# A change to a kernel

A Trainium2 kernel in raw Bass. Each change is traced through the code before it is run; then its result is given, and at the end why.

## The inputs

From the reference program:

~~~python
kernel_name = 'mk_seq_postln_d2_jaxref_r8_e1b290'
~~~

The reference program's inputs, by name, type and shape:

~~~text
L0_attn_x: float32 [2, 1024, 128]
L0_attn_w_qkv: float32 [384, 128]
L0_attn_b_qkv: float32 [384]
L0_attn_w_out: float32 [128, 128]
L0_attn_b_out: float32 [128]
L0_ffn_Wqkv: float32 [6, 128, 3072]
L0_ffn_q_scale: float32 [6, 64]
L0_ffn_k_scale: float32 [6, 64]
L0_ffn_Wo: float32 [6, 1024, 128]
L0_ffn_ln_g: float32 [6, 128]
L0_ffn_ln_b: float32 [6, 128]
L0_ffn_W1: float32 [6, 128, 682]
L0_ffn_b1: float32 [6, 682]
L0_ffn_W2: float32 [6, 341, 128]
L0_ffn_b2: float32 [6, 128]
L1_attn_bind_key: float32 [128]
L1_attn_unbind_key: float32 [128]
L1_attn_gate: float32 [1]
L1_attn_decay: float32 []
L1_ffn_router_w: float32 [8, 128]
L1_ffn_wg: float32 [8, 128, 512]
L1_ffn_wu: float32 [8, 128, 512]
L1_ffn_wd: float32 [8, 512, 128]
~~~

## The kernel

This version passes the check below. Parts that the changes do not touch are left out, as marked.

~~~python
import concourse.bass as bass
from concourse import mybir
from contextlib import ExitStack
import numpy as np
F32, BF16, I32 = mybir.dt.float32, mybir.dt.bfloat16, mybir.dt.int32
ALU, AF, AX = mybir.AluOpType, mybir.ActivationFunctionType, mybir.AxisListType
P = 128
B, SEQ, D = 2, 1024, 128
TB = SEQ // P
TILES = B * TB
DEPTH, HEADS, DH, WINDOW = 6, 16, 64, 32
INNER = HEADS * DH
FF = int(D * 4 * 2 / 3)
QK_SCALE = 8.0
EPS = 1e-5
MASKED = -float(2 ** 120)
NEWTON = 10
AH, AD = 16, 8
PARTS = 3
# ... lines 20 to 191 stand in the diff
    NQ = len(QUADS)
    NT = NQ * GH
    NS = GH * TB
    LEAD, MAX_AT, OUT_AT = NS + 12, 2, 21
    SLOTS_G, RING = 4, 8
    KROWS = STACK + PARTS
    ctx = ExitStack()
# ... lines 199 to 208 stand in the diff
        NP = sb("max_parts", [P, PARTS * NS], BF16)
        MT = sb("max_rows", [PARTS * NS, P], BF16)
        PTr = [sb(f"probs_by_key{r}", [P, 512]) for r in range(RING)]
        Vs = [sb(f"v_group{r}", [P, TB, GH, 32]) for r in range(2)]
        OS = sb("out_rows", [P, SEQ])
        den = sb("denominator", [P, 2, TB * GH])
# ... lines 215 to 221 stand in the diff
        s_ready = sem("s_ready")
        s_free = sem("s_free")
        parts_done = sem("parts_done")
        rows_out = sem("rows_out")
        rows_in = sem("rows_in")
        v_copied = sem("v_copied")
        st_ready = sem("st_ready")
        exp_done = sem("exp_done")
        pv_done = sem("pv_done")
        biased = sem("residual_biased")
        o_kept = sem("o_kept")
        den_done = sem("den_done")
        block = ctx.enter_context(nc.Block())
        def ge(eng, sm, value):
            if value >= 1:
                eng.wait_ge(sm, value)
# ... lines 238 to 243 left out
        def output_at(g):
            it = g + 2
            return first_of(it) + (OUT_AT + 2 if it < GROUPS else 1 if it == GROUPS else 0)
# ... lines 247 to 258 stand in the diff
                    sp.dma_start(KS[r][b * n:(b + 1) * n, :, :], key[b * AD:b * AD + n]).then_inc(stacks[r], 16)
            def load_maxima(g):
                sp.wait_ge(s_free, maxima_at(g) + 1)
# ... lines 262 to 280 stand in the diff
                if u == 0:
                    pe.wait_ge(stacks[r], 16 * NLD * (g // SLOTS_G + 1))
                ge(pe, s_free, at - 1)
# ... lines 284 to 289 left out
            def turn_maxima(g):
# ... lines 291 to 293 left out
                pe.transpose(S[at % 2][0:PARTS * NS, 0:P // 2].bitcast(BF16), NP[:, :], identb[:, :]).then_inc(s_ready, 1)
            def turn_output(g):
# ... lines 296 to 298 left out
                for t in range(TB):
                    mm = pe.transpose(S[at % 2][:, t * P:(t + 1) * P], OS[:, t * P:(t + 1) * P], ident[:, :])
                mm.then_inc(s_ready, 1)
# ... lines 302 to 307 stand in the diff
                mm = pe.matmul(ST[n % 2][:, 0:q1 - q0], KS[r][0:KROWS, h, kt * P:(kt + 1) * P], QS[r][0:KROWS, h, q0:q1],
                               start=True, stop=True, skip_group_check=True)
                if q0 == kt * P:
                    mm = pe.matmul(ST[n % 2][:, 0:P], identb[:, :], cm[:, 1, :], start=False, stop=True, skip_group_check=True)
                mm.then_inc(st_ready, 1)
            def values(q):
                g, (kt, q0, q1) = q // NQ, QUADS[q % NQ]
                qc = q0 // 512
                if q % NQ == 0:
                    pe.wait_ge(v_copied, g + 1)
# ... lines 318 to 320 left out
                pe.wait_ge(exp_done, GH * q + GH)
                for h in range(GH):
                    mm = pe.matmul(OT[qc][32 * h:32 * h + 32, q0 - 512 * qc:q1 - 512 * qc], Vs[g % 2][:, kt, h, :],
# ... lines 324 to 335 stand in the diff
                        chunk(n)
                        if n % GH == 1 and n > GH:
                            values((n - GH - 1) // GH)
                    done = chunks_by(it, u)
                    if it == GROUPS + 1 and done == GROUPS * NT and chunks_by(it, u - 1) < done:
                        values(GROUPS * NQ - 1)
                    if 2 <= it and u == OUT_AT:
# ... lines 343 to 348 stand in the diff
                act.activation(OS[:, 512 * qc:512 * qc + 512], OT[qc][:, :], AF.Copy).then_inc(o_kept, 1)
            for n in range(GROUPS * NT):
                kt, q0, q1 = QUADS[n % NT // GH]
                ge(act, pv_done, n // GH - 1 if n >= RING else 0)
                act.wait_ge(st_ready, n + 1)
                act.activation(PTr[n % RING][:, 0:q1 - q0], ST[n % 2][:, 0:q1 - q0], AF.Exp, scale=float(AD) ** -0.5).then_inc(exp_done, 1)
                if n % NT == 7 * GH + 3:
                    keep_output(n // NT, 0)
                if n % NT == GH + 3 and n > NT:
                    keep_output(n // NT - 1, 1)
# ... lines 359 to 366 stand in the diff
                if u == 0:
                    ge(dve, parts_done, 4 * g)
                c = u // TB * TB + TURNS[u % TB]
                dve.tensor_reduce(NM[:, c:c + 1], S[at % 2][:, 0:(TURNS[u % TB] + 1) * P], AX.X, ALU.max, negate=True).then_inc(s_free, 1)
            def split_maxima(g):
# ... lines 372 to 377 left out
                dve.tensor_tensor(NL[:, :], NM[:, :], NP[:, 0:NS], ALU.subtract).then_inc(parts_done, 1)
# ... lines 379 to 381 left out
                dve.tensor_tensor(NP[:, 2 * NS:3 * NS], NL[:, :], NP[:, NS:2 * NS], ALU.subtract).then_inc(parts_done, 1)
# ... lines 383 to 387 left out
            def divide(g):
# ... lines 389 to 398 left out
                r0, c0 = (g // 4) * TB, (g % 4) * (GH * AD)
                dve.tensor_tensor(O[:, r0:r0 + TB, c0:c0 + GH * AD].rearrange("p t (h d) -> p t h d", h=GH), o4[:, :, :, 0:AD],
                                  dn[1].unsqueeze(3).broadcast_to([P, TB, GH, AD]), ALU.mult).then_inc(s_free, 1)
            for it in range(GROUPS + 2):
# ... lines 403 to 410 left out
                        divide(it - 2)
                if it < GROUPS:
                    split_maxima(it)
# ... lines 414 to 437 stand in the diff
    CT = TILES // CH
    ctx = ExitStack()
    with ctx:
        def sb(name, shape, dt=F32):
            return ctx.enter_context(nc.sbuf_tensor(name, shape, dt))
        def sem(name):
            return ctx.enter_context(nc.semaphore(name))
        woT = sb("wo_turned", [P, D])
        OT = sb("o_turned", [P, TILES, P])
        Z, squares = (sb(n, [P, TILES, D]) for n in ("summed_a", "squares_a"))
        negm, sq, ve, rstd, half = (sb(n, [P, TILES]) for n in (
            "negative_mean_a", "square_sum_a", "var_eps_a", "rstd_a", "root_power_a"))
        bank = [ctx.enter_context(nc.psum_tensor(f"pR{r}", [P, 512], F32)) for r in range(8)]
        w_ready, w_kept, t_ready, t_kept, y_ready = (sem(n) for n in ("w_ready", "w_kept", "t_ready", "t_kept", "y_ready"))
        added, reduced, centred, squared, eps_done, half_set, rooted, normed = (sem(n) for n in (
            "added", "reduced", "centred", "squared", "eps_done", "half_set", "rooted", "normed"))
        block = ctx.enter_context(nc.Block())
# ... lines 455 to 457 left out
        def _(sp):
            for n in range(CH):
                sp.wait_ge(normed, CT * (n + 1))
                sp.dma_start(w["aside"][:, chunk(n), :], X[:, chunk(n), :]).then_inc(env["aside_stored"], 16)
        @block.tensor
        def _(pe):
            def turn(n):
                for j in range(CT):
                    mm = pe.transpose(bank[n][:, j * P:(j + 1) * P], O[:, CT * n + j, :], ident[:, :])
                mm.then_inc(t_ready, 1)
            def project(n):
                pe.wait_ge(t_kept, n + 1)
# ... lines 470 to 476 stand in the diff
            pe.wait_ge(w_kept, 1)
            project(0)
            turn(2)
# ... lines 480 to 484 left out
        def _(act):
            def keep(n):
                act.wait_ge(t_ready, n + 1)
                act.activation(OT[:, chunk(n), :], bank[n][:, :].rearrange("p (t n) -> p t n", t=CT), AF.Copy).then_inc(t_kept, 1)
            def square(n):
                act.wait_ge(centred, n + 1)
                for t in range(CT * n, CT * n + CT):
                    act.activation(squares[:, t, :], Z[:, t, :], AF.Square, bias=negm[:, t:t + 1], accum_out=sq[:, t:t + 1])\
                        .then_inc(squared, 1)
# ... lines 494 to 503 left out
        def _(pool):
            pool.memset(half[:, :], -0.5).then_inc(half_set, 1)
            pool.wait_ge(half_set, 1)
            for n in range(CH):
                pool.wait_ge(eps_done, n + 1)
                pool.tensor_tensor(rstd[:, chunk(n)], ve[:, chunk(n)], half[:, chunk(n)], ALU.pow).then_inc(rooted, 1)
        @block.vector
        def _(dve):
# ... lines 512 to 541 left out
def xpos_tables():
    half = np.arange(0, DH, 2, dtype=np.float32)
# ... lines 544 to 548 left out
    scale = np.power(base[None, :], power[:, None])
# ... lines 550 to 567 left out
LN_AT = SC_AT + 4 * DH
LAYER_COLUMNS = LN_AT + 3
# ... lines 570 to 572 left out
    for j, (src, h) in enumerate((("q_scale", 0), ("q_scale", 1), ("k_scale", 0), ("k_scale", 1))):
# ... lines 574 to 590 left out
    for k, src in enumerate(("ln_g", "ln_b", "b2")):
        sp.dma_start(W[:, LN_AT + k:LN_AT + k + 1], w[src][l, :].rearrange("(p a) -> p a", a=1)).then_inc(done, 16)
def window_layers(nc, env, w):
# ... lines 594 to 596 left out
    X, ident, identb = env["X"], env["ident"], env["identb"]
    NW = 4 + 1 + 1 + 6 + 2 + 6 + 3
    ctx = ExitStack()
    with ctx:
        def sb(name, shape, dt=F32):
            return ctx.enter_context(nc.sbuf_tensor(name, shape, dt))
        held = []
        def sem(name):
            held.append(nc.alloc_semaphore(name=f"w_{name}"))
            return held[-1]
        def sems(name, n):
            return [sem(f"{name}{k}") for k in range(n)]
        def banks(name):
            return [ctx.enter_context(nc.psum_tensor(f"{name}{r}", [P, 512], F32)) for r in range(2)]
        W = [env["W0"], sb("layer_weights1", [P, LAYER_COLUMNS])]
# ... lines 612 to 626 left out
        Vs = [sb(f"v_shifted{r}", [P, INNER]) for r in range(3)]
# ... lines 628 to 636 left out
        rstd = sb("ln_rstd", [P, 2])
# ... lines 638 to 645 left out
        x_turned, xT_ready, out_turned, out_kept = sem("x_turned"), sem("xT_ready"), sem("out_turned"), sem("out_kept")
        q_ready, squared, rotated, sumsq_done, added, scaled = (sems(n, 4) for n in (
            "q_ready", "squared", "rotated", "sumsq_done", "added", "scaled"))
        v_ready, v_kept, v_shifted = sems("v_ready", 2), sems("v_kept", 2), sems("v_shifted", 3)
# ... lines 650 to 658 left out
        block = ctx.enter_context(nc.Block())
# ... lines 660 to 669 left out
        def ge(eng, sm, value):
            if value > 0:
                eng.wait_ge(sm, value)
# ... lines 673 to 682 left out
        def _(sp):
            load_layer(sp, w, W[1], 1, w_loaded[1])
            sp.wait_ge(zeroed, 1)
            for s in range(STEPS):
                if s % TILES == 8 and s > TILES:
                    sp.wait_ge(x2_done, s // TILES * PB)
                    load_layer(sp, w, W[(s // TILES + 1) % 2], s // TILES + 1, w_loaded[(s // TILES + 1) % 2]) if s // TILES + 1 < DEPTH else None
                r = s % 3
                for v in range(2):
                    sp.wait_ge(v_kept[v], s + 1)
                    ge(sp, o_ready[v], s - 2)
                sp.dma_start(Vs[r][32:P, :], Vn[r][0:P - 32, :]).then_inc(v_shifted[r], 16)
                if s > 0:
                    sp.dma_start(Vs[r][0:32, :], Vn[(s - 1) % 3][P - 32:P, :]).then_inc(v_shifted[r], 16)
# ... lines 697 to 881 left out
        def _(pe):
            for n, bank in enumerate((A[0], A[1], C[0], C[1])):
                for j in range(4):
                    mm = pe.transpose(bank[:, j * P:(j + 1) * P], X[:, 4 * n + j, :], ident[:, :])
                mm.then_inc(x_turned, 1)
            pe.wait_ge(xT_ready, 4)
            pe.wait_ge(const_loaded, 32)
            pe.wait_ge(zeroed, 7)
            for r in range(PAIRS + 5):
                pe_body(pe, r)
            for n, bank in enumerate((A[0], A[1], C[0], C[1])):
                pe.wait_ge(x2_done, PAIRS - PB + 2 * n + 2)
                for j in range(4):
                    mm = pe.transpose(bank[:, j * P:(j + 1) * P], cols(X0f, STEPS - TILES + 4 * n + j), ident[:, :])
                mm.then_inc(out_turned, 1)
# ... lines 897 to 1206 left out
        def _(dve):
            dve.memset(qT[:, :, :, :, :], 0.0).then_inc(zeroed, 1)
            dve.memset(KT[:, :, 0:32], 0.0).then_inc(zeroed, 1)
            dve.memset(Vs[0][0:32, :], 0.0).then_inc(zeroed, 1)
            for t in (X0f, X1f):
                v = t[64:128, :].rearrange("p (b n) -> p b n", b=B)[:, :, 0:1]
                dve.memset(v, 0.0).then_inc(zeroed, 1)
            dve.memset(mhalf[:, :], -0.5).then_inc(zeroed, 1)
            dve.memset(magic[:, :], 0x5F3759DF).then_inc(zeroed, 1)
            dve.wait_ge(zeroed, 7)
            for r in range(PAIRS + 5):
                dve_body(dve, r)
# ... lines 1219 to 1279 left out
        def _(pool):
            pool.memset(PTz[:, :, :, :, :], 0.0).then_inc(zeroed_p, 1)
            pool.wait_ge(zeroed_p, 1)
            pool.memset(hT[:, :, :], 0.0).then_inc(zeroed_p, 1)
            pool.memset(hg[:, :, :], 0.0).then_inc(zeroed_p, 1)
            pool.wait_ge(const_loaded, 32)
            pool.wait_ge(x_turned, 4)
            pool.wait_ge(env["aside_stored"], 64)
            pool.wait_ge(zeroed, 7)
            pool_body(pool, -1)
            for r in range(PAIRS + 5):
                pool_body(pool, r)
    nc.clear_and_free_semaphores(held)
    nc.all_engine_barrier()
def residual_and_memory(nc, env, w):
    X, ident = env["X"], env["ident"]
    CH = 4
    CT = TILES // CH
    ctx = ExitStack()
    with ctx:
        def sb(name, shape, dt=F32):
            return ctx.enter_context(nc.sbuf_tensor(name, shape, dt))
        def sem(name):
            return ctx.enter_context(nc.semaphore(name))
# ... lines 1304 to 1310 left out
        negm, sq, ve, rstd, shift, half = (sb(n, [P, 2, TILES]) for n in (
            "negative_mean", "square_sum", "var_eps", "rstd", "shift", "root_power"))
        bank = [ctx.enter_context(nc.psum_tensor(f"pM{r}", [P, 512], F32)) for r in range(8)]
        OUT = [bank[6], bank[7], bank[4], bank[5]]
        spread, loaded, gate_in = sem("spread"), sem("loaded"), sem("gate_in")
# ... lines 1316 to 1319 left out
        added, reduced, centred, squared, eps_done, rooted, shifted = ([sem(f"{n}{k}") for k in "bc"] for n in (
            "added", "reduced", "centred", "squared", "eps_done", "rooted", "shifted"))
        normed_b, normed_c, turned, scanned, out_ready = (sem(n) for n in ("normed_b", "normed_c", "turned", "scanned", "out_ready"))
        block = ctx.enter_context(nc.Block())
# ... lines 1324 to 1326 left out
        def _(sp):
            for n in range(CH):
                sp.dma_start(T[:, chunk(n), :], w["aside"][:, chunk(n), :]).then_inc(aside_in[n], 16)
            for k, key in enumerate(("bind", "unbind")):
                rows = w["circulant"][k].rearrange("(p n) -> p n", n=2 * D + 1)
                for half_row in range(2):
                    sp.dma_start(rows[:, half_row * D:(half_row + 1) * D],
                                 w[key].rearrange("(a n) -> a n", a=1).broadcast_to([P, D])).then_inc(spread, 16)
            sp.dma_start(gate[:, :], w["gate"].rearrange("(a n) -> a n", a=1).broadcast_to([P, 1])).then_inc(gate_in, 16)
            sp.dma_start(dcy[:, 0:1], w["decay"].rearrange("(a n) -> a n", a=1).broadcast_to([P, 1])).then_inc(gate_in, 16)
            sp.wait_ge(spread, 64)
            for k, mat in enumerate((bindM, unbindM)):
                src = w["circulant"][k][D:D + 2 * D * (D - 1) + 2 * D].rearrange("(p n) -> p n", n=2 * D)[:, 0:D]
                sp.dma_start(mat[:, :], src).then_inc(loaded, 16)
        @block.tensor
        def _(pe):
            def turn(n):
# ... lines 1344 to 1368 left out
        def _(act):
# ... lines 1370 to 1397 left out
        def _(pool):
# ... lines 1399 to 1414 left out
        def _(dve):
# ... lines 1416 to 1477 left out
EX, TOPK, FE = 8, 2, 512
NTOK = B * SEQ
CAP = max(1, int(1.25 * NTOK / EX))
# ... lines 1481 to 1484 left out
PICKS = TOPK * TILES
# ... lines 1486 to 1488 left out
    parts = [np.tile(te % EX, (P, 1)), (te % EX * CAP)[:, None], np.tile(np.arange(PICKS) % TILES * TOPK + np.arange(PICKS) // TILES + 1, (P, 1)),
             np.tile(np.arange(SLOT_TILES), (P, 1)), te[:, None]]
    return np.ascontiguousarray(np.concatenate(parts, axis=1).astype(np.float32))
# ... lines 1492 to 1500 left out
def routed_experts(nc, env, w, Z):
    X, ident = env["X"], env["ident"]
    HALF = P // 2
# ... lines 1504 to 1507 left out
    ctx = ExitStack()
    with ctx:
        def sb(name, shape, dt=F32):
            return ctx.enter_context(nc.sbuf_tensor(name, shape, dt))
        def sem(name):
            return ctx.enter_context(nc.semaphore(name))
# ... lines 1514 to 1516 left out
        xT = sb("xT_route", [P, TILES, P])
# ... lines 1518 to 1536 left out
        V = sb("slot_of_pick", [P, PICKS])
# ... lines 1538 to 1554 left out
        negm, sq, ve, rstd, shift, half = (sb(n, [P, TILES]) for n in (
            "negative_mean_d", "square_sum_d", "var_eps_d", "rstd_d", "shift_d", "root_power_d"))
        bank = [ctx.enter_context(nc.psum_tensor(f"pQ{r}", [P, 512], F32)) for r in range(8)]
        G, U, XT, Y = bank[0:2], bank[2:4], bank[4:6], bank[6:8]
        loaded, x_stored, rw_ready, rw_kept, turned, kept, lg_ready, expd = (sem(n) for n in (
            "loaded", "x_stored", "rw_ready", "rw_kept", "turned", "kept", "lg_ready", "expd"))
        chain, key_done, key_turned, cand_done, compared, counted, took, T_done = (sem(n) for n in (
            "chain", "key_done", "key_turned", "cand_done", "compared", "counted", "took", "threshold_done"))
# ... lines 1563 to 1570 left out
        y_sum, reduced, centred, squared, half_set, eps_done, rooted, shifted, normed, stored = (sem(n) for n in (
            "y_sum", "reduced", "centred", "squared", "half_set", "eps_done", "rooted", "shifted", "normed", "stored"))
        block = ctx.enter_context(nc.Block())
# ... lines 1574 to 1754 left out
        def _(dve):
# ... lines 1756 to 1760 left out
            def wide(v):
                return v.unsqueeze(2).broadcast_to([P, TILES, EX])
# ... lines 1763 to 1855 left out
            def summed(b):
# ... lines 1857 to 1866 left out
                dve.tensor_reduce(negm[:, t0:t1], Z[:, t0:t1, :], AX.X, ALU.add).then_inc(reduced, 1)
                dve.wait_ge(reduced, b + 1)
                dve.tensor_scalar(negm[:, t0:t1], negm[:, t0:t1], -1.0 / D, None, ALU.mult).then_inc(centred, 1)
            def variance(b):
                t0, t1 = LN_BATCHES[b]
                dve.wait_ge(squared, t1)
                dve.tensor_scalar(ve[:, t0:t1], sq[:, t0:t1], 1.0 / D, EPS, ALU.mult, ALU.add).then_inc(eps_done, 1)
            summed(0)
            for b in range(1, len(LN_BATCHES)):
# ... lines 1876 to 1899 stand in the diff
                            ("aside", (P, TILES, D), F32), ("circulant", (2, D * (2 * D + 1)), F32),
                            ("tokens_in", (1 + TOPK * NTOK, D), F32), ("expert_rows", (1 + TOPK * NTOK, D), F32)):
        w[name] = nc.dram_tensor(name, shape, dt, kind="Internal").ap()
    ctx = ExitStack()
    with ctx:
        def tokens(scope, name):
            return scope.enter_context(nc.sbuf_tensor(name, [P, TILES, D], F32))
        X = tokens(ctx, "tokens")
        ident = ctx.enter_context(nc.sbuf_tensor("ident", [P, P], F32))
# ... lines 1909 to 1924 stand in the diff
        residual_and_memory(nc, env, w)
        with ExitStack() as scope:
# ... lines 1927 to 1945 left out
    given.update(identity=_np.eye(P, dtype=_np.float32), rope=rope_tables(), xpos=xpos_tables(),
                 route_consts=routing_constants(), bits=threshold_bits())
# ... lines 1948 to 1958 left out
~~~

## The check

Each version is built for the chip and then run in the instruction-level simulator with its race detector on. The run must end, and the outputs must be finite and agree with the reference within bounds. A version can fail by a data race, a semaphore race, a deadlock, NaN or inf, wrong values, a read of memory that it has not written, or a refusal by the build. The simulator fills memory that was never written with NaN and refuses most reads of bytes that still belong to an earlier tile.

## Change 1, to the kernel above

~~~diff
--- before.py
+++ after.py
@@ -20,172 +20,14 @@
 GH = 4
 GROUPS = B * AH // GH
 STACK = PARTS * PARTS * AD
-STORES = (PARTS, 2 * PARTS - 1)
 def rope_tables():
     inv = np.power(np.float32(10000.0), -np.arange(0, AD, 2, dtype=np.float32) / np.float32(AD))
     ang = np.arange(SEQ, dtype=np.float32)[:, None] * inv[None, :]
     cos, sin = np.cos(ang), np.sin(ang)
     both = np.stack([np.repeat(cos, 2, axis=1), np.stack([-sin, sin], axis=2).reshape(SEQ, AD)], 0)
     return np.ascontiguousarray(np.tile(both.transpose(2, 0, 1), (AH, 1, 1)).astype(np.float32))
-def layernorm_all(nc, src, dst, scratch, label="ln"):
-    ctx = ExitStack()
-    with ctx:
-        def sb(name, shape):
-            return ctx.enter_context(nc.sbuf_tensor(name, shape, F32))
-        mean, var, rstd, half = (sb(f"{label}_{n}", [P, TILES]) for n in ("mean", "var", "rstd", "half"))
-        step = ctx.enter_context(nc.semaphore("ln_step"))
-        squared = ctx.enter_context(nc.semaphore("ln_squared"))
-        rooted = ctx.enter_context(nc.semaphore("ln_rooted"))
-        block = ctx.enter_context(nc.Block())
-        def wide(t):
-            return t[:, :].unsqueeze(2).broadcast_to([P, TILES, D])
-        @block.vector
-        def _(dve):
-            dve.memset(half[:, :], -0.5).then_inc(step, 1)
-            dve.tensor_reduce(mean[:, :], src[:, :, :], AX.X, ALU.add).then_inc(step, 1)
-            dve.wait_ge(step, 2)
-            dve.tensor_scalar(mean[:, :], mean[:, :], 1.0 / D, None, ALU.mult).then_inc(step, 1)
-            dve.wait_ge(step, 3)
-            dve.tensor_tensor(dst[:, :, :], src[:, :, :], wide(mean), ALU.subtract).then_inc(step, 1)
-            dve.wait_ge(squared, 1)
-            dve.tensor_reduce(var[:, :], scratch[:, :, :], AX.X, ALU.add).then_inc(step, 1)
-            dve.wait_ge(step, 5)
-            dve.tensor_scalar(var[:, :], var[:, :], 1.0 / D, EPS, ALU.mult, ALU.add).then_inc(step, 1)
-            dve.wait_ge(rooted, 1)
-            dve.tensor_tensor(dst[:, :, :], dst[:, :, :], wide(rstd), ALU.mult).then_inc(step, 1)
-            dve.wait_ge(step, 7)
-        @block.scalar
-        def _(act):
-            act.wait_ge(step, 4)
-            act.activation(scratch[:, :, :], dst[:, :, :], AF.Square).then_inc(squared, 1)
-        @block.gpsimd
-        def _(pool):
-            pool.wait_ge(step, 6)
-            pool.tensor_tensor(rstd[:, :], var[:, :], half[:, :], ALU.pow).then_inc(rooted, 1)
-def project_heads(nc, env, w, V):
-    X, ident = env["X"], env["ident"]
-    ctx = ExitStack()
-    with ctx:
-        def sb(name, shape, dt=F32):
-            return ctx.enter_context(nc.sbuf_tensor(name, shape, dt))
-        def sem(name):
-            return ctx.enter_context(nc.semaphore(name))
-        wr = sb("w_rows", [P, 5, D])
-        wT = sb("w_turned", [P, 5, D])
-        bias = sb("qk_bias", [P, 4])
-        bv = sb("v_bias", [P, D])
-        rope = sb("rope_tab", [P, 2, SEQ])
-        xT = sb("xT_all", [P, B * SEQ])
-        raw = sb("raw", [P, 4, 512])
-        rot = sb("rot", [P, 2, 512])
-        left = sb("left", [P, 2, 512])
-        parts = [[sb(f"part{m}{j}", [P, 512], BF16) for j in range(PARTS)] for m in range(2)]
-        bank = [ctx.enter_context(nc.psum_tensor(f"pP{r}", [P, 512], F32)) for r in range(4)]
-        loaded, turned, kept, wready, wkept = sem("loaded"), sem("turned"), sem("kept"), sem("wready"), sem("wkept")
-        qk_ready, biased, chain, split = sem("qk_ready"), sem("biased"), sem("chain"), sem("split")
-        stored = [sem(f"stored{m}") for m in range(2)]
-        v_ready, v_kept = sem("v_ready"), sem("v_kept")
-        block = ctx.enter_context(nc.Block())
-        bqkv = w["a_b_qkv"]
-        LOADS = 3 + 4 + 2 + 4 + 1 + 1
-        @block.sync
-        def _(sp):
-            for m, row in enumerate((0, 0, D, D, 2 * D)):
-                src = w["a_w_qkv"][row:row + D, :]
-                if m in (1, 3):
-                    for e in range(2):
-                        sp.dma_start(wr[e:P:2, m, :], src[1 - e:D:2, :]).then_inc(loaded, 16)
-                else:
-                    sp.dma_start(wr[:, m, :], src).then_inc(loaded, 16)
-            for m, row in enumerate((0, 0, D, D)):
-                src = bqkv[row:row + D].rearrange("(p a) -> p a", a=1)
-                if m in (1, 3):
-                    for e in range(2):
-                        sp.dma_start(bias[e:P:2, m:m + 1], src[1 - e:D:2, :], allow_slow_non_contiguous=True).then_inc(loaded, 16)
-                else:
-                    sp.dma_start(bias[:, m:m + 1], src).then_inc(loaded, 16)
-            sp.dma_start(bv[:, :], bqkv[2 * D:3 * D].rearrange("(a n) -> a n", a=1).broadcast_to([P, D])).then_inc(loaded, 16)
-            sp.dma_start(rope[:, :, :], w["rope"]).then_inc(loaded, 16)
-            for c in range(4):
-                for m in range(2):
-                    sp.wait_ge(split, 2 * c + m + 1)
-                    for j in range(PARTS + (PARTS - 1) * m):
-                        sp.dma_start(w["stacked"][m, c // 2, j, :, :, 512 * (c % 2):512 * (c % 2) + 512].rearrange("d h n -> h d n"),
-                                     parts[m][j % PARTS][:, :]).then_inc(stored[m], 16)
-            for m in range(2):
-                sp.wait_ge(stored[m], 16 * 4 * STORES[m])
-        @block.tensor
-        def _(pe):
-            for n in range(4):
-                for j in range(4):
-                    mm = pe.transpose(bank[n][:, j * P:(j + 1) * P], X[:, 4 * n + j, :], ident[:, :])
-                mm.then_inc(turned, 1)
-            pe.wait_ge(loaded, 16 * LOADS)
-            for m in range(5):
-                pe.wait_ge(kept, m // 4 + 1 if m < 4 else 2)
-                mm = pe.transpose(bank[m // 4][:, m % 4 * P:(m % 4 + 1) * P], wr[:, m, :], ident[:, :])
-                if m >= 3:
-                    mm.then_inc(wready, 1)
-            pe.wait_ge(wkept, 2)
-            pe.wait_ge(kept, 4)
-            for c in range(4):
-                for m in range(4):
-                    if c:
-                        pe.wait_ge(biased, 4 * (c - 1) + m + 1)
-                    pe.matmul(bank[m][:, :], wT[:, m, :], xT[:, 512 * c:512 * (c + 1)], start=True, stop=True).then_inc(qk_ready, 1)
-            for n in range(4):
-                pe.wait_ge(biased, 12 + n + 1)
-                for j in range(4):
-                    t = 4 * n + j
-                    mm = pe.matmul(bank[n][:, j * P:(j + 1) * P], xT[:, t * P:(t + 1) * P], wT[:, 4, :], start=True, stop=True)
-                mm.then_inc(v_ready, 1)
-        @block.scalar
-        def _(act):
-            for n in range(4):
-                act.wait_ge(turned, n + 1)
-                act.activation(xT[:, 512 * n:512 * (n + 1)], bank[n][:, :], AF.Copy).then_inc(kept, 1)
-            act.wait_ge(wready, 1)
-            act.activation(wT[:, 0:4, :], bank[0][:, :].rearrange("p (m n) -> p m n", m=4), AF.Copy).then_inc(wkept, 1)
-            act.wait_ge(wready, 2)
-            act.activation(wT[:, 4, :], bank[1][:, 0:P], AF.Copy).then_inc(wkept, 1)
-            for c in range(4):
-                for m in range(4):
-                    act.wait_ge(qk_ready, 4 * c + m + 1)
-                    if c:
-                        act.wait_ge(chain, 2 * (6 * (c - 1)) + 6 * (m // 2) + 2)
-                    act.activation(raw[:, m, :], bank[m][:, :], AF.Identity, bias=bias[:, m:m + 1]).then_inc(biased, 1)
-        @block.vector
-        def _(dve):
-            dve.wait_ge(loaded, 16 * LOADS)
-            n = 0
-            for c in range(4):
-                for m in range(2):
-                    t = slice(512 * (c % 2), 512 * (c % 2) + 512)
-                    r, lf = rot[:, m, :], left[:, m, :]
-                    dve.wait_ge(biased, 4 * c + 2 * m + 2)
-                    dve.tensor_tensor(r, raw[:, 2 * m, :], rope[:, 0, t], ALU.mult).then_inc(chain, 1)
-                    dve.tensor_tensor(lf, raw[:, 2 * m + 1, :], rope[:, 1, t], ALU.mult).then_inc(chain, 1)
-                    dve.wait_ge(chain, n + 2)
-                    dve.tensor_tensor(r, r, lf, ALU.add).then_inc(chain, 1)
-                    dve.wait_ge(chain, n + 3)
-                    if c:
-                        dve.wait_ge(stored[m], 16 * STORES[m] * c)
-                    dve.tensor_copy(parts[m][0][:, :], r).then_inc(chain, 1)
-                    dve.wait_ge(chain, n + 4)
-                    dve.tensor_tensor(lf, r, parts[m][0][:, :], ALU.subtract).then_inc(chain, 1)
-                    dve.wait_ge(chain, n + 5)
-                    dve.tensor_copy(parts[m][1][:, :], lf).then_inc(chain, 1)
-                    dve.wait_ge(chain, n + 6)
-                    dve.tensor_tensor(parts[m][2][:, :], lf, parts[m][1][:, :], ALU.subtract).then_inc(split, 1)
-                    dve.wait_ge(split, 2 * c + m + 1)
-                    n += 6
-            for n in range(4):
-                dve.wait_ge(v_ready, n + 1)
-                dve.tensor_tensor(V[:, 4 * n:4 * n + 4, :], bank[n][:, :].rearrange("p (t n) -> p t n", t=4),
-                                  bv[:, :].unsqueeze(1).broadcast_to([P, 4, D]), ALU.add).then_inc(v_kept, 1)
-            dve.wait_ge(v_kept, 4)
-def causal_attention(nc, env, w, V, O):
-    identb, ident = env["identb"], env["ident"]
+def causal_from_tokens(nc, env, w, V, O):
+    X, identb, ident = env["X"], env["identb"], env["ident"]
     QUADS = [(0, 0, 512), (3, 384, 512), (0, 512, 1024), (2, 256, 512), (1, 512, 1024), (1, 128, 512),
              (2, 512, 1024), (7, 896, 1024), (3, 512, 1024), (6, 768, 1024), (4, 512, 1024), (5, 640, 1024)]
     TURNS = (7, 0, 6, 1, 5, 2, 4, 3)
@@ -199,10 +41,22 @@
     with ctx:
         def sb(name, shape, dt=F32):
             return ctx.enter_context(nc.sbuf_tensor(name, shape, dt))
+        held = []
         def sem(name):
-            return ctx.enter_context(nc.semaphore(name))
+            held.append(nc.alloc_semaphore(name=f"c_{name}"))
+            return held[-1]
         QS = [sb(f"q_stack{r}", [P, GH, SEQ], BF16) for r in range(SLOTS_G)]
         KS = [sb(f"k_stack{r}", [P, GH, SEQ], BF16) for r in range(SLOTS_G)]
+        wr = sb("w_rows", [P, 5, D])
+        wT = sb("w_turned", [P, 5, D])
+        bias = sb("qk_bias", [P, 4])
+        bv = sb("v_bias", [P, D])
+        rope = sb("rope_tab", [P, 2, SEQ])
+        xT = sb("xT_all", [P, B * SEQ])
+        raw = [sb(f"raw{r}", [P, 4, 512]) for r in range(2)]
+        rot = sb("rot", [P, 2, 512])
+        left = sb("left", [P, 2, 512])
+        parts = [[[sb(f"part{r}{m}{j}", [P, 512], BF16) for j in range(PARTS)] for m in range(2)] for r in range(2)]
         cm = sb("causal_by_query", [P, 2, P], BF16)
         NM = sb("minus_max", [P, NS])
         NL = sb("max_left", [P, NS])
@@ -215,7 +69,14 @@
         S = [ctx.enter_context(nc.psum_tensor(f"pS{r}", [P, SEQ], F32)) for r in range(2)]
         ST = [ctx.enter_context(nc.psum_tensor(f"pT{r}", [P, 512], F32)) for r in range(2)]
         OT = [ctx.enter_context(nc.psum_tensor(f"pO{r}", [P, 512], F32)) for r in range(2)]
-        ones_set = [sem("ones_set_v"), sem("ones_set_p")]
+        ones_set = sem("ones_set")
+        x_in, rope_in = ([sem(f"{n}{r}") for r in range(2)] for n in ("x_in", "rope_in"))
+        w_in, bias_in, bv_in, bo_in, ident_cast = (sem(n) for n in ("w_in", "bias_in", "bv_in", "bo_in", "ident_cast"))
+        x_turned, x_kept, w_turned, w_kept = (sem(n) for n in ("x_turned", "x_kept", "w_turned", "w_kept"))
+        qk_ready, scaled, rotated, cast, rest, split = (sem(n) for n in ("qk_ready", "scaled", "rotated", "cast", "rest", "split"))
+        late_step, late_split = sem("late_step"), sem("late_split")
+        job_ready, job_kept = sem("job_ready"), sem("job_kept")
+        stored = [sem(f"stored{b}") for b in range(B)]
         v_cleared = sem("v_cleared")
         mask_in = sem("mask_in")
         stacks = [sem(f"stacks{r}") for r in range(SLOTS_G)]
@@ -247,12 +108,18 @@
         def chunks_by(it, u):
             return max(0, min(GROUPS * NT, (NS * it + u + 1 - LEAD) * NT // NS))
         NLD = 2 * PARTS
+        JOBS = [("turn", 2), ("turn", 3), ("v", 0), ("v", 1)] + [("qk", c, m) for c in (2, 3) for m in range(4)] + [("v", 2), ("v", 3)]
+        NJ, EARLY_JOBS = len(JOBS), 6
+        BANKS = ST + OT
+        FIRST = [BANKS, [S[m // 2][:, 512 * (m % 2):512 * (m % 2) + 512] for m in range(4)]]
+        STORED = 16 * 2 * (PARTS + 2 * PARTS - 1)
         @block.sync
         def _(sp):
             def load_stacks(g):
                 r, n = g % SLOTS_G, PARTS * AD
                 q, key = (w["stacked"][m, g // 4, :, :, (g % 4) * GH:(g % 4 + 1) * GH, :].rearrange("k d h n -> (k d) h n") for m in range(2))
-                sp.wait_ge(ones_set[r % 2], r // 2 + 1)
+                sp.wait_ge(ones_set, r + 1)
+                sp.wait_ge(stored[g // 4], STORED)
                 ge(sp, st_ready, NT * (g - SLOTS_G + 1))
                 for b in range(PARTS):
                     sp.dma_start(QS[r][b * n:(b + 1) * n, :, :], q[0:n]).then_inc(stacks[r], 16)
@@ -262,19 +129,96 @@
                 sp.dma_start(w["maxima"].rearrange("(r n) -> r n", n=P), MT[:, :]).then_inc(rows_out, 16)
                 sp.wait_ge(rows_out, 16 * g + 16)
                 sp.dma_start(QS[g % SLOTS_G][STACK:KROWS, :, :], w["maxima"].rearrange("(p h n) -> p h n", p=3, h=GH)).then_inc(rows_in, 16)
+            def store(c, m, j):
+                for i in (j, j + PARTS) if m and j < PARTS - 1 else (j,):
+                    sp.dma_start(w["stacked"][m, c // 2, i, :, :, 512 * (c % 2):512 * (c % 2) + 512].rearrange("d h n -> h d n"),
+                                 parts[c % 2][m][j][:, :]).then_inc(stored[c // 2], 16)
+            def load_rope(r):
+                sp.dma_start(rope[:, :, 512 * r:512 * r + 512], w["rope"][:, :, 512 * r:512 * r + 512]).then_inc(rope_in[r], 16)
+            def load_tokens(r):
+                sp.dma_start(X[:, TB * r:TB * r + TB, :], w["x"][SEQ * r:SEQ * r + SEQ, :].rearrange("(t p) d -> p t d", p=P)).then_inc(x_in[r], 16)
+            def late_stores(c):
+                for m in range(2):
+                    sp.wait_ge(late_split, 2 * (c - 2) + m + 1)
+                    for j in range(PARTS):
+                        store(c, m, j)
+            bqkv = w["a_b_qkv"]
+            sp.dma_start(ident[:, :], w["identity"]).then_inc(x_in[0], 16)
+            load_tokens(0)
+            load_rope(0)
+            for m, row in enumerate((0, 0, D, D)):
+                src = bqkv[row:row + D].rearrange("(p a) -> p a", a=1)
+                if m in (1, 3):
+                    for e in range(2):
+                        sp.dma_start(bias[e:P:2, m:m + 1], src[1 - e:D:2, :], allow_slow_non_contiguous=True).then_inc(bias_in, 16)
+                else:
+                    sp.dma_start(bias[:, m:m + 1], src).then_inc(bias_in, 16)
+            load_rope(1)
+            load_tokens(1)
             sp.dma_start(cm[:, :, :], w["causal"]).then_inc(mask_in, 16)
+            sp.dma_start(bv[:, :], bqkv[2 * D:3 * D].rearrange("(a n) -> a n", a=1).broadcast_to([P, D])).then_inc(bv_in, 16)
+            sp.dma_start(env["wo"][:, :], w["a_w_out"]).then_inc(env["out_loaded"], 16)
+            for c in range(2):
+                for j in range(PARTS - 1):
+                    for m in range(2):
+                        sp.wait_ge(cast, 4 * c + 2 * j + m + 1)
+                        store(c, m, j)
+                for m in range(2):
+                    sp.wait_ge(split, 2 * c + m + 1)
+                    store(c, m, PARTS - 1)
             for g in range(SLOTS_G):
                 load_stacks(g)
+            sp.wait_ge(w_turned, 2)
+            sp.dma_start(wr[:, 0, :], w["a_b_out"].rearrange("(a n) -> a n", a=1).broadcast_to([P, D])).then_inc(bo_in, 16)
             load_layer(sp, w, env["W0"], 0, env["w0_loaded"])
             sp.dma_start(env["xpos"][:], w["xpos"]).then_inc(env["const_loaded"], 16)
             sp.dma_start(env["mask"][:], w["mask"]).then_inc(env["const_loaded"], 16)
             for g in range(GROUPS):
                 load_maxima(g)
+                if g < 2:
+                    late_stores(2 + g)
                 if g >= 1 and g - 1 + SLOTS_G < GROUPS:
                     load_stacks(g - 1 + SLOTS_G)
         @block.tensor
         def _(pe):
+            def turn_tokens(n, out):
+                for j in range(4):
+                    mm = pe.transpose(out[:, j * P:(j + 1) * P], X[:, 4 * n + j, :], ident[:, :])
+                return mm
+            def project(c, m, out):
+                return pe.matmul(out[:, :], wT[:, m, :], xT[:, 512 * c:512 * (c + 1)], start=True, stop=True, skip_group_check=True)
+            def job(j):
+                kind, out = JOBS[j], BANKS[j % 4]
+                if j < 4:
+                    pe.wait_ge(rotated, j // 2 + 1)
+                else:
+                    pe.wait_ge(job_kept, j - 3)
+                if kind[0] == "turn":
+                    pe.wait_ge(x_in[1], 16)
+                    mm = turn_tokens(kind[1], out)
+                elif kind[0] == "qk":
+                    mm = project(kind[1], kind[2], out)
+                else:
+                    for i in range(4):
+                        t = 4 * kind[1] + i
+                        mm = pe.matmul(out[:, i * P:(i + 1) * P], xT[:, t * P:(t + 1) * P], wT[:, 4, :], start=True, stop=True,
+                                       skip_group_check=True)
+                mm.then_inc(job_ready, 1)
+            pe.wait_ge(x_in[0], 32)
+            for n in range(2):
+                turn_tokens(n, S[0][:, 512 * n:512 * n + 512]).then_inc(x_turned, 1)
+            pe.wait_ge(w_in, 16 * 7)
+            for m in range(5):
+                mm = pe.transpose(S[1][:, m * P:(m + 1) * P], wr[:, m, :], ident[:, :])
+                if m >= 3:
+                    mm.then_inc(w_turned, 1)
+            pe.wait_ge(x_kept, 2)
+            pe.wait_ge(w_kept, 2)
+            for c in range(2):
+                for m in range(4):
+                    project(c, m, FIRST[c][m]).then_inc(qk_ready, 1)
             pe.wait_ge(mask_in, 16)
+            pe.wait_ge(ident_cast, 1)
             def row_block(g, u):
                 h, qt = u // TB, TURNS[u % TB]
                 at, r = rows_at(g, u), g % SLOTS_G
@@ -302,6 +246,8 @@
             def chunk(n):
                 g, (kt, q0, q1), h = n // NT, QUADS[n % NT // GH], n % GH
                 r = g % SLOTS_G
+                if n == 0:
+                    pe.wait_ge(job_kept, NJ)
                 if n % NT == 0:
                     pe.wait_ge(rows_in, 16 * g + 16)
                 ge(pe, exp_done, n - 1)
@@ -324,12 +270,16 @@
                                    PTr[(GH * q + h) % RING][:, 0:q1 - q0], start=(kt == 0), stop=True, skip_group_check=True)
                 mm.then_inc(pv_done, 1)
             done = 0
+            for j in range(EARLY_JOBS):
+                job(j)
             for it in range(GROUPS + 2):
                 if it == GROUPS:
                     turn_maxima(GROUPS - 1)
                 for u in range(NS):
                     if it < GROUPS:
                         row_block(it, u)
+                    if it == 0 and u % 2 == 0 and EARLY_JOBS + u // 2 < NJ:
+                        job(EARLY_JOBS + u // 2)
                     if 1 <= it < GROUPS and u == MAX_AT:
                         turn_maxima(it - 1)
                     for n in range(done, chunks_by(it, u)):
@@ -343,6 +293,38 @@
                         turn_output(it - 2)
         @block.scalar
         def _(act):
+            for m, row in enumerate((0, 0, D, D, 2 * D)):
+                src = w["a_w_qkv"][row:row + D, :]
+                if m in (1, 3):
+                    for e in range(2):
+                        act.dma_start(wr[e:P:2, m, :], src[1 - e:D:2, :]).then_inc(w_in, 16)
+                else:
+                    act.dma_start(wr[:, m, :], src).then_inc(w_in, 16)
+            for n in range(2):
+                act.wait_ge(x_turned, n + 1)
+                act.activation(xT[:, 512 * n:512 * n + 512], S[0][:, 512 * n:512 * n + 512], AF.Copy).then_inc(x_kept, 1)
+            act.wait_ge(w_turned, 1)
+            act.activation(wT[:, 0:4, :], S[1][:, 0:4 * P].rearrange("p (m n) -> p m n", m=4), AF.Copy).then_inc(w_kept, 1)
+            act.wait_ge(w_turned, 2)
+            act.activation(wT[:, 4, :], S[1][:, 4 * P:5 * P], AF.Copy).then_inc(w_kept, 1)
+            for c in range(2):
+                for m in range(2):
+                    act.wait_ge(rotated, 2 * c + m + 1)
+                    act.activation(parts[c][m][0][:, :], rot[:, m, :], AF.Copy).then_inc(cast, 1)
+                for m in range(2):
+                    act.wait_ge(rest, 2 * c + m + 1)
+                    act.activation(parts[c][m][1][:, :], left[:, m, :], AF.Copy).then_inc(cast, 1)
+            for j, kind in enumerate(JOBS):
+                act.wait_ge(job_ready, j + 1)
+                if kind[0] == "turn":
+                    act.activation(xT[:, 512 * kind[1]:512 * kind[1] + 512], BANKS[j % 4][:, :], AF.Copy).then_inc(job_kept, 1)
+                elif kind[0] == "qk":
+                    act.wait_ge(bias_in, 16 * 6)
+                    act.activation(raw[kind[1] - 2][:, kind[2], :], BANKS[j % 4][:, :], AF.Identity, bias=bias[:, kind[2]:kind[2] + 1])\
+                        .then_inc(job_kept, 1)
+                else:
+                    act.activation(V[:, 4 * kind[1]:4 * kind[1] + 4, :], BANKS[j % 4][:, :].rearrange("p (t n) -> p t n", t=4), AF.Copy)\
+                        .then_inc(job_kept, 1)
             def keep_output(g, qc):
                 act.wait_ge(pv_done, NQ * g + (6 if qc == 0 else NQ))
                 ge(act, s_ready, output_at(g - 1) + 1 if g else 0)
@@ -359,8 +341,43 @@
             keep_output(GROUPS - 1, 1)
         @block.vector
         def _(dve):
-            for r in (0, 2):
-                dve.memset(KS[r][64:96, :, :], 1.0).then_inc(ones_set[0], 1)
+            def scale(c, m):
+                if c:
+                    dve.wait_ge(split, m + 1)
+                for k in range(2):
+                    dve.wait_ge(qk_ready, 4 * c + 2 * m + k + 1)
+                    dve.scalar_tensor_tensor((rot, left)[k][:, m, :], FIRST[c][2 * m + k][:, :], bias[:, 2 * m + k:2 * m + k + 1],
+                                             rope[:, k, 512 * c:512 * c + 512], ALU.add, ALU.mult).then_inc(scaled, 1)
+            def rotate(c, m):
+                dve.wait_ge(scaled, 4 * c + 2 * m + 2)
+                dve.tensor_tensor(rot[:, m, :], rot[:, m, :], left[:, m, :], ALU.add).then_inc(rotated, 1)
+            def first_rest(c, m):
+                dve.wait_ge(cast, 4 * c + m + 1)
+                dve.tensor_tensor(left[:, m, :], rot[:, m, :], parts[c][m][0][:, :], ALU.subtract).then_inc(rest, 1)
+            def last_part(c, m):
+                dve.wait_ge(cast, 4 * c + m + 3)
+                dve.tensor_tensor(parts[c][m][2][:, :], left[:, m, :], parts[c][m][1][:, :], ALU.subtract).then_inc(split, 1)
+            dve.wait_ge(x_in[0], 32)
+            dve.tensor_copy(identb[:, :], ident[:, :]).then_inc(ident_cast, 1)
+            dve.wait_ge(bias_in, 16 * 6)
+            dve.wait_ge(rope_in[0], 16)
+            scale(0, 0)
+            scale(0, 1)
+            rotate(0, 0)
+            rotate(0, 1)
+            first_rest(0, 0)
+            first_rest(0, 1)
+            last_part(0, 0)
+            dve.wait_ge(rope_in[1], 16)
+            scale(1, 0)
+            last_part(0, 1)
+            scale(1, 1)
+            rotate(1, 0)
+            rotate(1, 1)
+            first_rest(1, 0)
+            first_rest(1, 1)
+            last_part(1, 0)
+            last_part(1, 1)
             def largest(g, u):
                 at = rows_at(g, u)
                 dve.wait_ge(s_ready, at + 1)
@@ -414,24 +431,58 @@
             dve.wait_ge(s_free, output_at(GROUPS - 1) + 1)
         @block.gpsimd
         def _(pool):
-            for r in (1, 3):
-                pool.memset(KS[r][64:96, :, :], 1.0).then_inc(ones_set[1], 1)
-                pool.wait_ge(ones_set[1], r // 2 + 1)
+            for r in range(SLOTS_G):
+                pool.memset(KS[r][64:96, :, :], 1.0).then_inc(ones_set, 1)
+                pool.wait_ge(ones_set, r + 1)
             for r in range(2):
                 pool.memset(Vs[r][:, :, :, :], 0.0).then_inc(v_cleared, 1)
             pool.wait_ge(v_cleared, 2)
             for r in range(2):
                 pool.memset(Vs[r][:, :, :, AD:AD + 1], 1.0).then_inc(v_cleared, 1)
             pool.wait_ge(v_cleared, 4)
-            pool.wait_ge(env["out_loaded"], 32)
+            def copy_values(g):
+                r0, c0 = (g // 4) * TB, (g % 4) * (GH * AD)
+                pool.tensor_tensor(Vs[g % 2][:, :, :, 0:AD], V[:, r0:r0 + TB, c0:c0 + GH * AD].rearrange("p t (h d) -> p t h d", h=GH),
+                                   bv[:, c0:c0 + GH * AD].rearrange("p (h d) -> p h d", h=GH).unsqueeze(1).broadcast_to([P, TB, GH, AD]), ALU.add)\
+                    .then_inc(v_copied, 1)
+            pool.wait_ge(bv_in, 16)
+            pool.wait_ge(job_kept, 4)
+            copy_values(0)
+            copy_values(1)
+            pool.wait_ge(stored[0], STORED)
+            for r in range(2):
+                pool.wait_ge(rope_in[r], 16)
+            n = 0
+            for c in range(2):
+                pool.wait_ge(job_kept, 8 + 4 * c)
+                for m in range(2):
+                    a, b, p = rot[:, m, :], left[:, m, :], parts[c][m]
+                    t = slice(512 * c, 512 * c + 512)
+                    if c:
+                        pool.wait_ge(late_split, m + 1)
+                    pool.tensor_tensor(a, raw[c][:, 2 * m, :], rope[:, 0, t], ALU.mult).then_inc(late_step, 1)
+                    pool.tensor_tensor(b, raw[c][:, 2 * m + 1, :], rope[:, 1, t], ALU.mult).then_inc(late_step, 1)
+                    pool.wait_ge(late_step, n + 2)
+                    pool.tensor_tensor(a, a, b, ALU.add).then_inc(late_step, 1)
+                    pool.wait_ge(late_step, n + 3)
+                    pool.tensor_copy(p[0][:, :], a).then_inc(late_step, 1)
+                    pool.wait_ge(late_step, n + 4)
+                    pool.tensor_tensor(b, a, p[0][:, :], ALU.subtract).then_inc(late_step, 1)
+                    pool.wait_ge(late_step, n + 5)
+                    pool.tensor_copy(p[1][:, :], b).then_inc(late_step, 1)
+                    pool.wait_ge(late_step, n + 6)
+                    pool.tensor_tensor(p[2][:, :], b, p[1][:, :], ALU.subtract).then_inc(late_split, 1)
+                    n += 6
+            pool.wait_ge(bo_in, 16)
+            pool.wait_ge(x_kept, 2)
             for n in range(4):
-                X4 = env["X"][:, 4 * n:4 * n + 4, :]
-                pool.tensor_tensor(X4, X4, env["bo"][:, :].unsqueeze(1).broadcast_to([P, 4, D]), ALU.add).then_inc(biased, 1)
-            for g in range(GROUPS):
-                ge(pool, pv_done, NQ * (g - 1))
-                r0, c0 = (g // 4) * TB, (g % 4) * (GH * AD)
-                pool.tensor_copy(Vs[g % 2][:, :, :, 0:AD], V[:, r0:r0 + TB, c0:c0 + GH * AD].rearrange("p t (h d) -> p t h d", h=GH))\
-                    .then_inc(v_copied, 1)
+                X4 = X[:, 4 * n:4 * n + 4, :]
+                pool.tensor_tensor(X4, X4, wr[:, 0, :].unsqueeze(1).broadcast_to([P, 4, D]), ALU.add).then_inc(biased, 1)
+            pool.wait_ge(job_kept, NJ)
+            for g in range(2, GROUPS):
+                pool.wait_ge(pv_done, NQ * (g - 1))
+                copy_values(g)
+    nc.clear_and_free_semaphores(held)
 def project_out_normalized(nc, env, w, O):
     X, ident, wo = env["X"], env["ident"], env["wo"]
     CH = 4
@@ -470,7 +521,7 @@
                 for j in range(CT):
                     mm = pe.matmul(bank[4 + n][:, j * P:(j + 1) * P], OT[:, CT * n + j, :], woT[:, :], start=True, stop=True)
                 mm.then_inc(y_ready, 1)
-            pe.wait_ge(env["out_loaded"], 32)
+            pe.wait_ge(env["out_loaded"], 16)
             pe.transpose(bank[4][:, 0:P], wo[:, :], ident[:, :]).then_inc(w_ready, 1)
             turn(0)
             turn(1)
@@ -1876,24 +1927,6 @@
                 summed(b)
                 variance(b - 1)
             variance(len(LN_BATCHES) - 1)
-def load_tokens(nc, env, w, X, ident, identb):
-    ctx = ExitStack()
-    with ctx:
-        loaded = ctx.enter_context(nc.semaphore("x_loaded"))
-        cast = ctx.enter_context(nc.semaphore("ident_cast"))
-        block = ctx.enter_context(nc.Block())
-        @block.sync
-        def _(sp):
-            sp.dma_start(ident[:, :], w["identity"]).then_inc(loaded, 16)
-            sp.dma_start(X[:, :, :], w["x"].rearrange("(t p) d -> p t d", p=P)).then_inc(loaded, 16)
-            sp.dma_start(env["wo"][:, :], w["a_w_out"]).then_inc(env["out_loaded"], 16)
-            sp.dma_start(env["bo"][:, :], w["a_b_out"].rearrange("(a n) -> a n", a=1).broadcast_to([P, D])).then_inc(env["out_loaded"], 16)
-            sp.wait_ge(loaded, 32)
-        @block.vector
-        def _(dve):
-            dve.wait_ge(loaded, 32)
-            dve.tensor_copy(identb[:, :], ident[:, :]).then_inc(cast, 1)
-            dve.wait_ge(cast, 1)
 def program(nc, w):
     w = dict(w)
     for name, shape, dt in (("stacked", (2, B, 2 * PARTS - 1, AD, AH, SEQ), BF16), ("maxima", (PARTS * GH * SEQ,), BF16),
@@ -1909,16 +1942,14 @@
         identb = ctx.enter_context(nc.sbuf_tensor("ident_bf16", [P, P], BF16))
         env = {"X": X, "ident": ident, "identb": identb}
         ahead = ctx.enter_context(ExitStack())
-        for name, shape, dt in (("wo", [P, D], F32), ("bo", [P, D], F32), ("W0", [P, LAYER_COLUMNS], F32),
+        for name, shape, dt in (("wo", [P, D], F32), ("W0", [P, LAYER_COLUMNS], F32),
                                 ("xpos", [P, TB, 4 * DH], F32), ("mask", [P, TB, 4 * WINDOW], BF16)):
             env[name] = ahead.enter_context(nc.sbuf_tensor(f"{name}_ahead", shape, dt))
         for name in ("out_loaded", "w0_loaded", "const_loaded", "aside_stored"):
             env[name] = ctx.enter_context(nc.semaphore(f"{name}_ahead"))
-        load_tokens(nc, env, w, X, ident, identb)
         with ExitStack() as scope:
             V, O = (tokens(scope, n) for n in ("values", "attended"))
-            project_heads(nc, env, w, V)
-            causal_attention(nc, env, w, V, O)
+            causal_from_tokens(nc, env, w, V, O)
             project_out_normalized(nc, env, w, O)
         window_layers(nc, env, w)
         ahead.close()
~~~

### Trace

1. Hunks in order.
- `STORES`, `layernorm_all` and `project_heads` go. `causal_attention` becomes `causal_from_tokens`.
- Semaphores come from `alloc_semaphore` into `held`. The projection buffers (`wr`, `wT`, `rope`, `xT`, `raw`, `rot`, `left`, `parts`) move in.
- Many new semaphores and a `JOBS` list over `BANKS = ST + OT` appear, with `FIRST` over `ST`, `OT` and the `S` halves.
- SP gains token, rope and bias loads and stack stores. PE gains turns, projections and jobs. ACT gains weight loads, casts and job copies.
- DVE gains `scale`/`rotate`/`first_rest`/`last_part`. Pool gains all ones memsets, a biased `copy_values`, the late halves and the residual bias from `wr[:, 0, :]`.
- `out_loaded` is now waited at 16. `load_tokens` and `bo` go. A clear of `held` ends the function.

2. Load counts. `w_in` gets m=0,2,4 once and m=1,3 twice: 3+4=7, and the wait is `16 * 7`. `bias_in` gets 2+4=6, waited at `16 * 6`. `x_in[0]` gets `ident` and tokens, 32, waited at 32. `out_loaded` now has only the `wo` load, so 16 is its full count. Each wait is for the full total, as the DMA page of the Trainium skill requires.

3. First PE work. Transposes n=0,1 write the two banks of `S[0]`, and ACT reads bank n after `x_turned` n+1. Weight turns 0..3 fill the first bank of `S[1]`, turn 4 the second, so the ACT read after `w_turned` 1 meets the PE write in another bank. `project(1, m)` rewrites these banks after `x_kept` 2 and `w_kept` 2. No collision.

4. DVE chain against ACT. Are the counts aligned? For c=0 ACT casts part 0 of m=0,1 (cast 1,2), then part 1 (3,4). `first_rest` waits 4c+m+1 and `last_part` 4c+m+3, which match. `scaled` runs 2,4,6,8; `rotate` waits 4c+2m+2. `scale(1,0)` waits split 1, made by `last_part(0,0)`, which needed cast 3, hence rest 1 and cast 1; so `rot[:,0]` and `left[:,0]` have no pending reader. `scale(1,1)` comes after `last_part(0,1)`, split 2. No cycle: ACT needs rotated 1,2 then rest 1,2, and DVE issues them in that order.

5. Operands. `scalar_tensor_tensor` reads one PSUM tensor, an SBUF [P,1] bias and SBUF `rope`, so the one-PSUM-tensor rule holds. Pool reads only SBUF `V`, `bv`, `raw`, `rope` and `wr`. The arithmetic (bank+bias)*rope equals the old two steps.

6. Stores. Per c: query parts 3, key parts 2+2+1=5, so 8. `stored[0]` collects c=0,1: 16 DMAs, 256. `STORED` is 16*2*(3+5)=256. The SP waits 4c+2j+m+1 on `cast` match ACT's order, and part 2 waits `split`. The key indices j and j+3 reproduce the old `j % PARTS`.

7. Do row blocks overwrite `S` while DVE still scales from it? `row_block(0,0)` waits `stacks[0]`; those loads wait `stored[0]` at 256, whose last store waits split 4, after `scale(1,1)`. Closed. KS rows 64:96 are set before the load by `sp.wait_ge(ones_set, r + 1)`.

8. Jobs. Indices: 0,1 turns; 2,3 values; 4..7 qk c=2; 8..11 qk c=3; 12,13 values. Jobs 0,1 wait rotated 1 and jobs 2,3 rotated 2, so `FIRST[0]` has been read. Job j≥4 waits `job_kept` j-3, the release of its bank. Job 4 needs `xT` from job 0 (kept 1); job 8 needs job 1 (kept 5 ≥ 2). Six run early; u=0,2,...,14 of it=0 run 6..13. `chunks_by(0,31)` is negative before the clamp since LEAD=44, so no chunk precedes them, and `pe.wait_ge(job_kept, NJ)` guards chunk 0. `values` follows in PE order into the released OT banks.

9. Late halves on Pool. `stored[0]` at 256 proves that DVE, ACT and the stores have finished with `rot`, `left` and `parts`. `job_kept` 8 and 12 cover `raw[0]` and `raw[1]`. Each trip makes 6 `late_step` increments, with waits n+2..n+6, every same-engine dependency included. For c=1 it waits late_split m+1 before reusing `rot`. The parts index is c, and `store` uses c%2 of 2 and 3, the same.

10. Could SP and Pool lock each other? SP does `load_maxima(0)`, `late_stores(2)`, `load_maxima(1)`, `late_stores(3)`, `load_stacks(4)`. Pool's late work needs `stored[0]` at 256, `rope_in` and jobs run before or inside it=0. `load_maxima(0)` needs group 0's rows, which need stack 0. `load_stacks(4)` waits `stored[1]` at 256, whose 16 stores precede it. Pool's `pv_done` waits start at group 2 after that work. No cycle shows.

11. Values and residual. `copy_values(0)` and (1) read tiles 0..7, kept by jobs 2,3 (`job_kept` 4). Later groups wait NJ and `pv_done` 12*(g-1). The bias on `X` waits `x_kept` 2 and `job_kept` 12, so all four turns have read `X`. `wr[:,0]` is reloaded after `w_turned` 2, and PE matmuls complete in program order.

12. Space. The printed buffers of this scope sum in bytes: tokens 24576, identities 768, `wo` 512, `xpos`+`mask` 10240, stacks 65536, `wr`+`wT` 5120, `bias`+`bv` 528, `rope` 8192, `xT` 8192, `raw` 16384, `rot`+`left` 8192, `parts` 12288, `cm` 512, maxima 704, `PTr` 16384, `Vs` 8192, `OS` 4096, `den` 256: 190672. Against about 212,800 usable, about 22,100 remain for `W0`, about 5,500 columns. `SC_AT`, on which `LAYER_COLUMNS` rests, is left out, so the total cannot be formed; tight, but not shown to overflow.

13. Clearing. `nc.clear_and_free_semaphores(held)` is last, where `window_layers` follows the same call with `nc.all_engine_barrier()`. If freed numbers are reused by `project_out_normalized`, PE's `w_ready` increment might be unordered with the clear. Whether the call or the next block's entry synchronises is not printed, and the Trainium skill does not say. All the DMAs on held semaphores are awaited by their consumers before the block ends. This stays open.

14. Weighing. Every data path and count traced closes. The riskiest new access is the rewrite of the S banks by `row_block`, closed by `sp.wait_ge(stored[g // 4], STORED)`. Left over are the unbarriered clear, a possible semaphore race, and the tight space. Neither is shown to fail, so a pass is the more likely forecast.

Verdict before the run: it passes the check (chance of passing: 69 in 100).

### Result

The version failed with a semaphore race.

~~~text
SemaphoreRace: PE (I-4960) increments semaphore 104:w_ready from 0 to 1 but is not ordered after Pool (I-4945), which cleared it: on hardware the increment may land before that and be discarded.
~~~

## Trying a fix

Step 13 left exactly this open. The Pool instruction I-4945 is the clear made by `nc.clear_and_free_semaphores(held)`, and PE's I-4960 is the `w_ready` increment in `project_out_normalized`, on freed number 104. An all-engine barrier after the clear, as `window_layers` has, must order them.

~~~diff
--- before.py
+++ after.py
@@ -484,4 +484,5 @@
                 copy_values(g)
     nc.clear_and_free_semaphores(held)
+    nc.all_engine_barrier()
 def project_out_normalized(nc, env, w, O):
     X, ident, wo = env["X"], env["ident"], env["wo"]
~~~

The barrier puts every engine's later work, PE's `w_ready` increment included, after Pool's clear, and `window_layers` uses the same pair of calls. It adds no buffer and no semaphore count. Every engine reaches it after the block, so no deadlock is expected. The remaining risk is a data race or wrong values in a later stage that this message hid; the traced counts and the space, already accepted by the build, make that small. Chance of passing: 91 in 100.

The patched version passed the check.

The run confirms that the added `nc.all_engine_barrier()` removes the race and that no other fault shows in this check; it was not run on a chip. The patch cures the fault. The barrier orders every engine after the clear, while the message names only PE's increment of `w_ready`.

## Why change 1 failed

The rule comes from the message: an increment must be ordered after the clear of its semaphore. The architecture page of the Trainium skill supports it, since engines run in parallel and synchronize only through semaphores. PE's one wait before the increment, `pe.wait_ge(env["out_loaded"], 16)`, is fed by the `wo` load and says nothing of Pool's clear. Before the change, `causal_attention` took scoped semaphores from `nc.semaphore` and had no such clear.

A chip could be harmed: with the increment lost, ACT, which likely waits on `w_ready`, never keeps `woT`, and PE stalls at `pe.wait_ge(w_kept, 1)`.

The trace in hindsight. Step 13 reached the exact place but left the matter open, and step 14 ranked it below a pass, since the call or the next block's entry might order the engines. The printed contrast told against that: `window_layers` puts an explicit barrier after the same call, which would likely be needless if the call synchronised. The patched version adds that barrier and passes.

Step 5's list of what Pool reads is too short: Pool also reads `rot`, `left`, `parts` and `X`. These lie in SBUF too, so the step's conclusion stands. Step 12 opened a space total that could not be formed and called it tight; it had no bearing. Step 7's split 4 for the last store and step 10's `16 stores` for `stored[1]`, 8 for each of c=2 and 3, hold.

To carry over. When a change replaces scoped semaphores with `alloc_semaphore` and a final clear-and-free, check that the first increment of any later semaphore that can take a freed number is ordered after that clear, by a barrier or by another chain of waits; a missing barrier where a sibling call has one is evidence of a fault.
